# A change to a kernel

A Trainium2 kernel in Tile for eight cores. Each change is traced through the code before it is run; then its result is given, and at the end why.

## The inputs

From the reference program:

~~~python
kernel_name = 'mk_flamingo_gated_d1_seqx_r4_ba1ed9'
~~~

The reference program's inputs, by name, type and shape, before any split over the cores:

~~~text
x: bfloat16 [4, 512, 512]
fside_BxS2xS2_0: bfloat16 [4, 512, 512]
ctx_1024: bfloat16 [4, 512, 256]
g_xattn: bfloat16 [1]
g_ffn: bfloat16 [1]
L0_ffn_gate_w: bfloat16 [16, 512]
L0_ffn_gate_b: bfloat16 [16]
L0_ffn_w1_shared: bfloat16 [512, 352]
L0_ffn_w2_shared: bfloat16 [352, 512]
L0_ffn_w3_shared: bfloat16 [512, 352]
L0_ffn_w1_routed: bfloat16 [16, 512, 352]
L0_ffn_w2_routed: bfloat16 [16, 352, 512]
L0_ffn_w3_routed: bfloat16 [16, 512, 352]
~~~

## The kernel

This version passes the check below.

~~~python
from concourse import mybir
import concourse.bass as bass
from concourse.masks import make_identity
F32 = mybir.dt.float32
BF16 = mybir.dt.bfloat16
FP16 = mybir.dt.float16
I16 = mybir.dt.int16
I32 = mybir.dt.int32
ALU = mybir.AluOpType
ACTF = mybir.ActivationFunctionType
AX = mybir.AxisListType
EPSQ = 1e-6
QMAX = 127.0
RND = 1536.0
NRES = 9
def input_shard_spec():
    ab = ("core_a", "core_b")
    return {
        "x": (ab, None, None),
        "fside_BxS2xS2_0": (ab, None, None),
        "ctx_1024": (ab, None, None),
    }
def rsqrt_newton(nc, pool, x, shape, tag, iters=3):
    i = pool.tile(shape, I32, name=f"{tag}_i")
    y = pool.tile(shape, F32, name=f"{tag}_y")
    u = pool.tile(shape, F32, name=f"{tag}_u")
    nc.vector.tensor_scalar(i[:], x.bitcast(I32), 1, None, ALU.arith_shift_right)
    nc.vector.tensor_scalar(y[:].bitcast(I32), i[:], -1.0, 1597463007.0, ALU.mult, ALU.add)
    for _ in range(iters):
        nc.vector.scalar_tensor_tensor(u[:], y[:], -0.5, y[:], ALU.mult, ALU.mult)
        nc.vector.tensor_tensor(u[:], u[:], x, ALU.mult)
        nc.vector.scalar_tensor_tensor(y[:], u[:], 1.5, y[:], ALU.add, ALU.mult)
    return y
def kernel(tc, ins, outs):
    nc = tc.nc
    V, S, G, T, SP = nc.vector, nc.scalar, nc.gpsimd, nc.tensor, nc.sync
    out = outs[0]
    x, guw, dw = ins["x"], ins["fside_BxS2xS2_0"], ins["ctx_1024"]
    NE, H = 16, 352
    CH = [(0, 128), (128, 128), (256, 96)]
    half = nc.vector.partition_id() % 2
    with (
        tc.sbuf_pool(name="const", bufs=1) as cp,
        tc.sbuf_pool(name="wts", bufs=1) as wp,
        tc.sbuf_pool(name="keep", bufs=1) as kp,
    ):
        xb = kp.tile([128, 4, 512], BF16, name="xb")
        wg = kp.tile([128, 4, 512], BF16, name="wg")
        wd = kp.tile([128, 4, 256], BF16, name="wd")
        for h, q in enumerate((SP, S)):
            q.dma_start(xb[:, 2 * h:2 * h + 2, :], x[0, h * 256:(h + 1) * 256, :].rearrange("(p j) d -> p j d", j=2))
        SP.dma_start(wg[:], guw[0].rearrange("(j p) d -> p j d", p=128))
        S.dma_start(wd[:], dw[0].rearrange("(j p) d -> p j d", p=128))
        gcol = cp.tile([128, 2], BF16, name="gcol")
        SP.dma_start(gcol[:, 0:1], ins["g_xattn"][None, :].to_broadcast([128, 1]))
        SP.dma_start(gcol[:, 1:2], ins["g_ffn"][None, :].to_broadcast([128, 1]))
        gwr = cp.tile([16, 512], BF16, name="gwr")
        SP.dma_start(gwr[:], ins["L0_ffn_gate_w"][:, :])
        gb = cp.tile([128, 16], BF16, name="gb")
        SP.dma_start(gb[:], ins["L0_ffn_gate_b"][None, :].to_broadcast([128, 16]))
        W1, W3, W2 = [], [], []
        def load_expert(pool, e):
            if e == 0:
                s1, s3, s2 = (ins[f"L0_ffn_w{i}_shared"][:, :] for i in (1, 3, 2))
            else:
                s1, s3, s2 = (ins[f"L0_ffn_w{i}_routed"][e - 1] for i in (1, 3, 2))
            w1 = pool.tile([128, 4, H], BF16, name=f"w1_{e}")
            w3 = pool.tile([128, 4, H], BF16, name=f"w3_{e}")
            w2 = pool.tile([128, 3, 512], BF16, name=f"w2_{e}")
            SP.dma_start(w1[:], s1.rearrange("(k p) h -> p k h", p=128))
            SP.dma_start(w3[:], s3.rearrange("(k p) h -> p k h", p=128))
            SP.dma_start(w2[:, 0:2, :], s2[0:256, :].rearrange("(k p) d -> p k d", p=128))
            SP.dma_start(w2[0:96, 2, :], s2[256:352, :])
            W1.append(w1)
            W3.append(w3)
            W2.append(w2)
        for e in range(NRES):
            load_expert(wp, e)
        idf = cp.tile([128, 128], F32, name="idf")
        make_identity(nc, idf[:])
        idb = cp.tile([128, 128], BF16, name="idb")
        idh = cp.tile([128, 128], FP16, name="idh")
        G.tensor_copy(idh[:], idf[:])
        G.tensor_copy(idb[:], idf[:])
        sel = cp.tile([16, 16, 128], BF16, name="sel")
        G.tensor_copy(sel[:], idb[0:16, 0:16].unsqueeze(2).to_broadcast([16, 16, 128]))
        hlf = cp.tile([128, 4], F32, name="hlf")
        G.memset(hlf[:, 0:2], 0.5)
        G.memset(hlf[:, 2:4], -0.5)
        ones = cp.tile([128, 128], FP16, name="ones")
        G.memset(ones[:], 1.0)
        epsc = cp.tile([128, 1], F32, name="epsc")
        V.memset(epsc[:], 1e-5)
        tg = cp.tile([128, 2], F32, name="tg")
        x1 = kp.tile([128, 2, 512], F32, name="x1")
        x2 = kp.tile([128, 2, 512], BF16, name="x2")
        x2T = kp.tile([128, 4, 256], BF16, name="x2T")
        probsT = kp.tile([16, 256], BF16, name="probsT")
        with (
            tc.sbuf_pool(name="s1", bufs=1) as sp,
            tc.psum_pool(name="p1", bufs=1) as pp,
        ):
            def small(n, name, dt=F32):
                return sp.tile([128, n], dt, name=name)
            st = sp.tile([128, 4, 6], F32, name="st")
            mv = sp.tile([128, 4, 2], F32, name="mv")
            sd, rs = small(4, "sd"), small(4, "rs")
            xn = sp.tile([128, 4, 512], FP16, name="xn")
            xa = sp.tile([128, 4, 512], FP16, name="xa")
            wa = sp.tile([128, 4, 512], BF16, name="wa")
            wda = sp.tile([128, 4, 256], BF16, name="wda")
            xm2 = sp.tile([128, 2, 512], FP16, name="xm2")
            xm1 = sp.tile([128, 512], FP16, name="xm1")
            dum = small(1, "dum")
            S.activation(dum[:], epsc[:], ACTF.Sqrt)
            for h in range(2):
                hs = slice(2 * h, 2 * h + 2)
                for j in (2 * h, 2 * h + 1):
                    V.bn_stats(st[:, j, :], xb[:, j, :])
                for j in (2 * h, 2 * h + 1):
                    V.bn_aggr(mv[:, j, :], st[:, j, :])
                S.activation(sd[:, hs], mv[:, hs, 1], ACTF.Sqrt, bias=epsc[:])
                V.reciprocal(rs[:, hs], sd[:, hs])
                for j in (2 * h, 2 * h + 1):
                    V.tensor_scalar(xn[:, j, :], xb[:, j, :], mv[:, j, 0:1], rs[:, j:j + 1], ALU.subtract, ALU.mult)
                V.tensor_scalar(xa[:, hs, :].bitcast(I16), xn[:, hs, :].bitcast(I16), 0x7FFF, None, ALU.bitwise_and)
                V.tensor_tensor(xm2[:, h, :], xa[:, 2 * h, :], xa[:, 2 * h + 1, :], ALU.max)
            V.tensor_tensor(xm1[:], xm2[:, 0, :], xm2[:, 1, :], ALU.max)
            for j in range(4):
                S.activation(wa[:, j, :], wg[:, j, :], ACTF.Abs)
            S.activation(wda[:], wd[:], ACTF.Abs)
            wm2 = sp.tile([128, 2, 512], BF16, name="wm2")
            wm1 = sp.tile([128, 512], BF16, name="wm1")
            V.tensor_tensor(wm2[:], wa[:, 0:2, :], wa[:, 2:4, :], ALU.max)
            V.tensor_tensor(wm1[:], wm2[:, 0, :], wm2[:, 1, :], ALU.max)
            def col_amax_T(m, c, ident, tag):
                ps = pp.tile([128, c, 128], m.dtype, name="ca", tag="ca", bufs=2)
                for k in range(c):
                    T.transpose(ps[:, k, :], m[:, k * 128:(k + 1) * 128], ident)
                am = small(c, f"{tag}_am")
                V.tensor_reduce(am[:], ps[:], axis=AX.X, op=ALU.max)
                return am
            def inv_floor(am, c, tag):
                V.tensor_scalar(am[:], am[:], EPSQ, None, ALU.max)
                iv = small(c, f"{tag}_iv")
                V.reciprocal(iv[:], am[:])
                return iv
            awg = col_amax_T(wm1, 4, idb[:], "wg")
            awgi = inv_floor(awg, 4, "wg")
            axx = col_amax_T(xm1, 4, idh[:], "xx")
            def bcast(col, c, tag):
                ps = pp.tile([128, c * 128], F32, name=f"bc_{tag}", tag="bc", bufs=2)
                for k in range(c):
                    T.transpose(ps[:, k * 128:(k + 1) * 128], col[:, k:k + 1].to_broadcast([128, 128]), idf[:])
                return ps
            r1, s0, s1_, y1_ = (small(4, f"q1_{i}") for i in range(4))
            V.scalar_tensor_tensor(r1[:], axx[:], EPSQ, awgi[:], ALU.max, ALU.mult)
            S.activation(s0[:], r1[:], ACTF.Sqrt)
            V.tensor_scalar(s1_[:], s0[:], EPSQ, None, ALU.max)
            sbp = bcast(s1_, 4, "s1")
            V.reciprocal(y1_[:], s1_[:])
            ybp = bcast(y1_, 4, "y1")
            sb = sp.tile([128, 512], F32, name="sb")
            yb = sp.tile([128, 512], F32, name="yb")
            S.copy(sb[:], sbp[:])
            S.copy(yb[:], ybp[:])
            zc = small(1, "zc")
            V.tensor_scalar(zc[:], s0[:, 0:1], 0.0, None, ALU.min)
            S.activation(tg[:], gcol[:], ACTF.Tanh, bias=zc[:])
            def quant(js, n, src, srca, bsb, bps, mx, iv, dst, by_pool, tag):
                c = n // 128
                m = len(js)
                lo, hi = js[0], js[-1] + 1
                for j in js:
                    scr = sp.tile([128, n], BF16, name="scr", tag="scr", bufs=2)
                    V.tensor_tensor_reduce(scr[:], srca[:, j, :], bps, 1.0, 0.0, ALU.mult, ALU.max, accum_out=mx[:, j:j + 1])
                V.tensor_scalar(mx[:, lo:hi], mx[:, lo:hi], EPSQ, 1.0 / QMAX, ALU.max, ALU.mult)
                V.reciprocal(iv[:, lo:hi], mx[:, lo:hi])
                qi = sp.tile([128, m, n], I16, name="qi", tag="qi", bufs=2)
                q = sp.tile([128, m, n], BF16, name="q", tag="q", bufs=2)
                for i, j in enumerate(js):
                    if j in by_pool:
                        t = sp.tile([128, n], F32, name="t", tag="t", bufs=4)
                        G.tensor_tensor(t[:], src[:, j, :], bsb, ALU.mult)
                        S.mul(qi[:, i, :], t[:], iv[:, j:j + 1])
                    else:
                        V.scalar_tensor_tensor(qi[:, i, :], src[:, j, :], iv[:, j:j + 1], bps, ALU.mult, ALU.mult)
                V.tensor_scalar(q[:], qi[:], QMAX, -QMAX, ALU.min, ALU.max)
                ps = pp.tile([128, c, m * 128], BF16, name="qT", tag="qT", bufs=2)
                for i in range(m):
                    for k in range(c):
                        T.transpose(ps[:, k, i * 128:(i + 1) * 128], q[:, i, k * 128:(k + 1) * 128], idb[:])
                S.copy(dst, ps[:])
            wqT = sp.tile([128, 4, 512], BF16, name="wqT")
            xqT = sp.tile([128, 4, 512], BF16, name="xqT")
            wsc, wiv, xsc, xiv = (small(4, f"sc_{i}") for i in range(4))
            for js in ((0, 1), (2, 3)):
                quant(js, 512, wg, wa, sb[:], sbp[:], wsc, wiv, wqT[:, :, js[0] * 128:(js[1] + 1) * 128], (1, 2, 3), "w")
            for js in ((0, 1), (2, 3)):
                quant(js, 512, xn, xa, yb[:], ybp[:], xsc, xiv, xqT[:, :, js[0] * 128:(js[1] + 1) * 128], (1, 3), "x")
            wscp = bcast(wsc, 4, "wsc")
            wscb = sp.tile([128, 512], F32, name="wscb")
            S.copy(wscb[:], wscp[:])
            dm2 = sp.tile([128, 2, 256], BF16, name="dm2")
            dm1 = sp.tile([128, 256], BF16, name="dm1")
            V.tensor_tensor(dm2[:], wda[:, 0:2, :], wda[:, 2:4, :], ALU.max)
            V.tensor_tensor(dm1[:], dm2[:, 0, :], dm2[:, 1, :], ALU.max)
            awd = col_amax_T(dm1, 2, idb[:], "wd")
            awdi = inv_floor(awd, 2, "wd")
            gwT = sp.tile([128, 4, 16], FP16, name="gwT")
            pg = pp.tile([128, 4, 16], BF16, name="pg", tag="ca", bufs=2)
            for k in range(4):
                T.transpose(pg[:, k, :], gwr[:, k * 128:(k + 1) * 128], idb[0:16, 0:16])
            V.tensor_copy(gwT[:], pg[:])
            psg = pp.tile([128, 16], F32, name="psg", tag="ca", bufs=2)
            for k in range(4):
                T.matmul(psg[:], ones[:], gwT[:, k, :], start=(k == 0), stop=(k == 3))
            gsum = small(16, "gsum")
            V.tensor_copy(gsum[:], psg[:])
            gb5 = sp.tile([128, 2, 16], F32, name="gb5")
            V.tensor_scalar(gb5[:], gb[:].unsqueeze(1).to_broadcast([128, 2, 16]), 0.5, None, ALU.add)
            a = sp.tile([128, 4, 256], F32, name="a")
            am = sp.tile([128, 256], F32, name="am")
            aa = sp.tile([128, 4, 256], F32, name="aa")
            for j in range(4):
                ph = pp.tile([128, 512], F32, name="ph", tag="ph", bufs=2)
                for k in range(4):
                    T.matmul(ph[:], xqT[:, k, j * 128:(j + 1) * 128], wqT[:, k, :], start=(k == 0), stop=(k == 3))
                hh = sp.tile([128, 512], F32, name="hh", bufs=2)
                V.tensor_tensor(hh[:], ph[:], wscb[:], ALU.mult)
                sg = sp.tile([128, 256], F32, name="sg", bufs=2)
                S.activation(sg[:], hh[:, 0:256], ACTF.Silu, scale=xsc[:, j:j + 1])
                V.scalar_tensor_tensor(a[:, j, :], hh[:, 256:512], xsc[:, j:j + 1], sg[:], ALU.mult, ALU.mult)
                S.activation(aa[:, j, :], a[:, j, :], ACTF.Abs)
                if j == 1:
                    V.tensor_tensor(am[:], aa[:, 0, :], aa[:, 1, :], ALU.max)
                elif j > 1:
                    V.tensor_tensor(am[:], aa[:, j, :], am[:], ALU.max)
            axa = col_amax_T(am, 2, idf[:], "xa")
            r2, s2_, y2_ = (small(2, f"q2_{i}") for i in range(3))
            V.scalar_tensor_tensor(r2[:], axa[:], EPSQ, awdi[:], ALU.max, ALU.mult)
            G.tensor_tensor(s2_[:], r2[:], hlf[:, 0:2], ALU.pow)
            V.tensor_scalar(s2_[:], s2_[:], EPSQ, None, ALU.max)
            s2p = bcast(s2_, 2, "s2")
            V.reciprocal(y2_[:], s2_[:])
            y2p = bcast(y2_, 2, "y2")
            sb2 = sp.tile([128, 256], F32, name="sb2")
            S.copy(sb2[:], s2p[:])
            dqT = sp.tile([128, 2, 512], BF16, name="dqT")
            aqT = sp.tile([128, 2, 256], BF16, name="aqT")
            dsc, div = small(4, "dsc"), small(4, "div")
            asc, aiv = small(2, "asc"), small(2, "aiv")
            ao = sp.tile([128, 2, 256], F32, name="ao")
            aoa = sp.tile([128, 2, 256], F32, name="aoa")
            V.tensor_copy(ao[:], a[:, bass.ds(half * 2, 2), :])
            V.tensor_copy(aoa[:], aa[:, bass.ds(half * 2, 2), :])
            quant((0, 1), 256, wd, wda, sb2[:], s2p[:], dsc, div, dqT[:, :, 0:256], (1,), "d")
            quant((2, 3), 256, wd, wda, sb2[:], s2p[:], dsc, div, dqT[:, :, 256:512], (2, 3), "d")
            quant((0, 1), 256, ao, aoa, None, y2p[:], asc, aiv, aqT[:], (), "a")
            dscp = bcast(dsc, 4, "dsc")
            dscb = sp.tile([128, 512], F32, name="dscb")
            S.copy(dscb[:], dscp[:])
            V.tensor_scalar(asc[:], asc[:], tg[:, 0:1], None, ALU.mult)
            st2 = sp.tile([128, 2, 6], F32, name="st2")
            mv2 = sp.tile([128, 2, 2], F32, name="mv2")
            rs2, ve2, hrs, nm2 = small(2, "rs2"), small(2, "ve2"), small(2, "hrs"), small(2, "nm2")
            lg = sp.tile([128, 2, 16], F32, name="lg")
            sc = sp.tile([128, 2, 16], F32, name="sc")
            pls = []
            for j in range(2):
                py = pp.tile([128, 512], F32, name="py", tag="ph", bufs=2)
                for k in range(2):
                    T.matmul(py[:], aqT[:, k, j * 128:(j + 1) * 128], dqT[:, k, :], start=(k == 0), stop=(k == 1))
                yy = sp.tile([128, 512], F32, name="yy", bufs=2)
                V.scalar_tensor_tensor(yy[:], py[:], asc[:, j:j + 1], dscb[:], ALU.mult, ALU.mult)
                V.tensor_tensor(x1[:, j, :], yy[:], xb[:, bass.ds(half * 2 + j, 1), :].rearrange("p a d -> p (a d)"), ALU.add)
                tp = pp.tile([128, 4, 128], F32, name="x1T", tag="qT", bufs=2)
                for k in range(4):
                    T.transpose(tp[:, k, :], x1[:, j, k * 128:(k + 1) * 128], idf[:])
                hi = sp.tile([128, 4, 128], FP16, name="hi", bufs=2)
                lo = sp.tile([128, 4, 128], FP16, name="lo", bufs=2)
                S.copy(hi[:], tp[:])
                V.bn_stats(st2[:, j, :], x1[:, j, :])
                V.tensor_tensor(lo[:], tp[:], hi[:], ALU.subtract)
                V.bn_aggr(mv2[:, j, :], st2[:, j, :])
                pl = pp.tile([128, 16], F32, name="pl", tag="ca", bufs=2)
                for k in range(4):
                    T.matmul(pl[:], hi[:, k, :], gwT[:, k, :], start=(k == 0), stop=False)
                for k in range(4):
                    T.matmul(pl[:], lo[:, k, :], gwT[:, k, :], start=False, stop=(k == 3))
                pls.append(pl)
            V.tensor_scalar(ve2[:], mv2[:, :, 1], 1e-5, None, ALU.add)
            G.tensor_tensor(rs2[:], ve2[:], hlf[:, 2:4], ALU.pow)
            V.tensor_scalar(nm2[:], mv2[:, :, 0], -1.0, None, ALU.mult)
            V.tensor_scalar(hrs[:], rs2[:], 0.5, None, ALU.mult)
            for j in range(2):
                V.scalar_tensor_tensor(lg[:, j, :], gsum[:], nm2[:, j:j + 1], pls[j][:], ALU.mult, ALU.add)
                S.activation(sc[:, j, :], lg[:, j, :], ACTF.Tanh, scale=hrs[:, j:j + 1])
            sc2 = sp.tile([128, 2, 16], F32, name="sc2")
            t8 = sp.tile([128, 2, 8], F32, name="t8")
            ssum = small(2, "ssum")
            probs = sp.tile([128, 2, 16], BF16, name="probs")
            V.scalar_tensor_tensor(sc[:], sc[:], 0.5, gb5[:], ALU.mult, ALU.add)
            for j in range(2):
                V.max(t8[:, j, :], sc[:, j, :])
            V.memset(t8[:, :, 4:8], -3e38)
            for j in range(2):
                V.match_replace(sc2[:, j, :], t8[:, j, :], sc[:, j, :], -3e38)
            V.tensor_reduce(ssum[:], t8[:, :, 0:4], axis=AX.X, op=ALU.add)
            V.tensor_tensor(sc2[:], sc2[:], sc[:], ALU.not_equal)
            V.reciprocal(ssum[:], ssum[:])
            V.tensor_tensor(sc2[:], sc2[:], sc[:], ALU.mult)
            for j in range(2):
                V.tensor_scalar(x2[:, j, :], x1[:, j, :], mv2[:, j, 0:1], rs2[:, j:j + 1], ALU.subtract, ALU.mult)
            ppT = pp.tile([16, 256], BF16, name="ppT", tag="bc", bufs=2)
            for j in range(2):
                V.tensor_scalar(probs[:, j, :], sc2[:, j, :], ssum[:, j:j + 1], None, ALU.mult)
                T.transpose(ppT[:, j * 128:(j + 1) * 128], probs[:, j, :], idb[:])
            V.tensor_copy(probsT[:], ppT[:])
            for j in range(2):
                ps = pp.tile([128, 4, 128], BF16, name="x2p", tag="qT", bufs=2)
                for k in range(4):
                    T.transpose(ps[:, k, :], x2[:, j, k * 128:(k + 1) * 128], idb[:])
                S.copy(x2T[:, :, j * 128:(j + 1) * 128], ps[:])
        fin = kp.tile([128, 2, 512], BF16, name="fin")
        with (
            tc.sbuf_pool(name="wts2", bufs=1, reuse_waits="tile") as wp2,
            tc.sbuf_pool(name="m1", bufs=2) as mp,
            tc.psum_pool(name="pacc", bufs=1) as pa,
            tc.psum_pool(name="ph", bufs=1) as ph_,
        ):
            for e in range(NRES, NE + 1):
                load_expert(wp2, e)
            acc = [pa.tile([128, 512], F32, name=f"acc{j}") for j in range(2)]
            for e in range(NE + 1):
                h1 = ph_.tile([128, 4, 256], F32, name="h1")
                h3 = ph_.tile([128, 4, 256], F32, name="h3")
                for wt, hp in ((W1[e], h1), (W3[e], h3)):
                    for c, (o, m) in enumerate(CH):
                        for k in range(4):
                            T.matmul(hp[0:m, c, :], wt[:, k, o:o + m], x2T[:, k, :], start=(k == 0), stop=(k == 3))
                g = mp.tile([128, 3, 256], BF16, name="g")
                if e == 0:
                    for c, (o, m) in enumerate(CH):
                        sl = mp.tile([128, 256], F32, name="sl")
                        S.activation(sl[0:m], h1[0:m, c, :], ACTF.Silu)
                        V.tensor_tensor(g[0:m, c, :], h3[0:m, c, :], sl[0:m], ALU.mult)
                else:
                    pb = ph_.tile([128, 256], F32, name="pb")
                    T.matmul(pb[:], sel[:, e - 1, :], probsT[:], start=True, stop=True)
                    hc = mp.tile([128, 3, 256], F32, name="hc")
                    for c, (o, m) in enumerate(CH):
                        S.copy(hc[0:m, c, :], h1[0:m, c, :])
                        V.tensor_tensor(hc[0:m, c, :], h3[0:m, c, :], hc[0:m, c, :], ALU.mult)
                        S.activation(hc[0:m, c, :], hc[0:m, c, :], ACTF.Silu)
                        V.tensor_tensor(g[0:m, c, :], pb[0:m, :], hc[0:m, c, :], ALU.mult)
                for j in range(2):
                    for c, (o, m) in enumerate(CH):
                        T.matmul(acc[j][:], g[0:m, c, j * 128:(j + 1) * 128], W2[e][0:m, c, :],
                                 start=(e == 0 and c == 0), stop=(e == NE and c == 2))
            for j in range(2):
                V.scalar_tensor_tensor(fin[:, j, :], acc[j][:], tg[:, 1:2], x1[:, j, :], ALU.mult, ALU.add)
        every_pool = tc.sbuf_pool(name="evp", bufs=1)
        every = every_pool.__enter__().tile([128, 8, 2, 512], BF16, name="every")
        with tc.collective(replica_groups=[list(range(8))], shared_outs=[every[:]], sems=1) as cc:
            (recv,) = cc.sems
            cc.remote_dma_broadcast_einops(every[:], fin[:], remote_sem=recv, repeat="R p j d -> S p R j d")
            cc.wait_inc(recv, 16, acquire=[every[:]])
        SP.dma_start(out[:, :, :].flatten_outer_dims().rearrange("(r p j) d -> p r (j d)", r=8, j=2),
                     every[:].rearrange("p r j d -> p r (j d)"))
        every_pool.__exit__(None, None, None)
~~~

## The check

Each version is built for the chip and then run in the instruction-level simulator with its race detector on. The run must end, and the outputs must be finite and agree with the reference within bounds. A version can fail by a data race, a semaphore race, a deadlock, NaN or inf, wrong values, a read of memory that it has not written, or a refusal by the build. The simulator fills memory that was never written with NaN and refuses most reads of bytes that still belong to an earlier tile. Tile gives a tile its slot at its first write; tiles of one tag take their slots in the order in which the code first writes them, while other ready work may be reordered; a deadlock over slots is found when the kernel is built.

## Change 1, to the kernel above

~~~diff
--- before.py
+++ after.py
@@ -1,6 +1,7 @@
 from concourse import mybir
 import concourse.bass as bass
-from concourse.masks import make_identity
+from concourse import dve_ops
+from concourse.masks import make_identity, make_upper_triangular
 F32 = mybir.dt.float32
 BF16 = mybir.dt.bfloat16
 FP16 = mybir.dt.float16
@@ -12,7 +13,7 @@
 EPSQ = 1e-6
 QMAX = 127.0
 RND = 1536.0
-NRES = 9
+NRES = 10
 def input_shard_spec():
     ab = ("core_a", "core_b")
     return {
@@ -37,16 +38,18 @@
     out = outs[0]
     x, guw, dw = ins["x"], ins["fside_BxS2xS2_0"], ins["ctx_1024"]
     NE, H = 16, 352
-    CH = [(0, 128), (128, 128), (256, 96)]
+    CO = (0, 128, 224)
     half = nc.vector.partition_id() % 2
     with (
         tc.sbuf_pool(name="const", bufs=1) as cp,
         tc.sbuf_pool(name="wts", bufs=1) as wp,
         tc.sbuf_pool(name="keep", bufs=1) as kp,
     ):
-        xb = kp.tile([128, 4, 512], BF16, name="xb")
-        wg = kp.tile([128, 4, 512], BF16, name="wg")
-        wd = kp.tile([128, 4, 256], BF16, name="wd")
+        sp_pool = tc.sbuf_pool(name="s1", bufs=1)
+        sp = sp_pool.__enter__()
+        xb = sp.tile([128, 4, 512], BF16, name="xb")
+        wg = sp.tile([128, 4, 512], BF16, name="wg")
+        wd = sp.tile([128, 4, 256], BF16, name="wd")
         for h, q in enumerate((SP, S)):
             q.dma_start(xb[:, 2 * h:2 * h + 2, :], x[0, h * 256:(h + 1) * 256, :].rearrange("(p j) d -> p j d", j=2))
         SP.dma_start(wg[:], guw[0].rearrange("(j p) d -> p j d", p=128))
@@ -70,7 +73,8 @@
             SP.dma_start(w1[:], s1.rearrange("(k p) h -> p k h", p=128))
             SP.dma_start(w3[:], s3.rearrange("(k p) h -> p k h", p=128))
             SP.dma_start(w2[:, 0:2, :], s2[0:256, :].rearrange("(k p) d -> p k d", p=128))
-            SP.dma_start(w2[0:96, 2, :], s2[256:352, :])
+            G.memset(w2[0:32, 2, :], 0.0)
+            SP.dma_start(w2[32:128, 2, :], s2[256:352, :])
             W1.append(w1)
             W3.append(w3)
             W2.append(w2)
@@ -82,8 +86,14 @@
         idh = cp.tile([128, 128], FP16, name="idh")
         G.tensor_copy(idh[:], idf[:])
         G.tensor_copy(idb[:], idf[:])
-        sel = cp.tile([16, 16, 128], BF16, name="sel")
-        G.tensor_copy(sel[:], idb[0:16, 0:16].unsqueeze(2).to_broadcast([16, 16, 128]))
+        iop = cp.tile([128, 1024], FP16, name="iop")
+        io1 = cp.tile([128, 256], BF16, name="io1")
+        tri = cp.tile([128, 128], BF16, name="tri")
+        oneb = cp.tile([128, 128], BF16, name="oneb")
+        G.memset(oneb[:], 1.0)
+        make_upper_triangular(nc, tri[:], val=1.0, diag=False)
+        G.iota(iop[:], [[1, 1024]], base=1, channel_multiplier=0, allow_small_or_imprecise_dtypes=True)
+        G.iota(io1[:], [[1, 256]], base=1, channel_multiplier=0, allow_small_or_imprecise_dtypes=True)
         hlf = cp.tile([128, 4], F32, name="hlf")
         G.memset(hlf[:, 0:2], 0.5)
         G.memset(hlf[:, 2:4], -0.5)
@@ -95,11 +105,11 @@
         x1 = kp.tile([128, 2, 512], F32, name="x1")
         x2 = kp.tile([128, 2, 512], BF16, name="x2")
         x2T = kp.tile([128, 4, 256], BF16, name="x2T")
-        probsT = kp.tile([16, 256], BF16, name="probsT")
-        with (
-            tc.sbuf_pool(name="s1", bufs=1) as sp,
-            tc.psum_pool(name="p1", bufs=1) as pp,
-        ):
+        r1k = kp.tile([128, 2, 16], F32, name="r1k")
+        cnt = kp.tile([128, 3, 16], I32, name="cnt")
+        k8 = kp.tile([128, 2, 8], F32, name="k8")
+        p8 = kp.tile([128, 2, 8], F32, name="p8")
+        with tc.psum_pool(name="p1", bufs=1) as pp:
             def small(n, name, dt=F32):
                 return sp.tile([128, n], dt, name=name)
             st = sp.tile([128, 4, 6], F32, name="st")
@@ -300,66 +310,176 @@
             t8 = sp.tile([128, 2, 8], F32, name="t8")
             ssum = small(2, "ssum")
             probs = sp.tile([128, 2, 16], BF16, name="probs")
+            ssum = small(2, "ssum")
             V.scalar_tensor_tensor(sc[:], sc[:], 0.5, gb5[:], ALU.mult, ALU.add)
             for j in range(2):
                 V.max(t8[:, j, :], sc[:, j, :])
             V.memset(t8[:, :, 4:8], -3e38)
             for j in range(2):
                 V.match_replace(sc2[:, j, :], t8[:, j, :], sc[:, j, :], -3e38)
-            V.tensor_reduce(ssum[:], t8[:, :, 0:4], axis=AX.X, op=ALU.add)
-            V.tensor_tensor(sc2[:], sc2[:], sc[:], ALU.not_equal)
-            V.reciprocal(ssum[:], ssum[:])
-            V.tensor_tensor(sc2[:], sc2[:], sc[:], ALU.mult)
+            mk = sp.tile([128, 2, 16], BF16, name="mk")
+            V.tensor_tensor(mk[:], sc2[:], sc[:], ALU.not_equal)
+            rk = pp.tile([128, 2, 16], F32, name="rk", tag="ca", bufs=2)
+            cn = pp.tile([128, 16], F32, name="cn", tag="bc", bufs=2)
+            T.matmul(cn[:], oneb[:], mk[:, 0, :], start=True, stop=False)
+            T.matmul(cn[:], oneb[:], mk[:, 1, :], start=False, stop=True)
+            T.matmul(rk[:, 0, :], tri[:], mk[:, 0, :], start=True, stop=True)
+            T.matmul(rk[:, 1, :], oneb[:], mk[:, 0, :], start=True, stop=False)
+            T.matmul(rk[:, 1, :], tri[:], mk[:, 1, :], start=False, stop=True)
+            V.tensor_scalar(cnt[:, 0, :], cn[:], 1.0, None, ALU.max)
+            V.scalar_tensor_tensor(r1k[:], rk[:], 1.0, mk[:], ALU.add, ALU.mult)
+            V.tensor_scalar(cnt[:, 2, :], cn[:], 1.0, 3.0, ALU.max, ALU.mult)
+            cum = small(16, "cum")
+            one16 = small(16, "one16")
+            G.memset(one16[:], 1.0)
+            V.tensor_tensor_scan(cum[:], one16[:], cn[:], 0.0, ALU.mult, ALU.add)
+            V.scalar_tensor_tensor(cnt[:, 1, :], cum[:], 256.0, cn[:], ALU.add, ALU.subtract)
             for j in range(2):
                 V.tensor_scalar(x2[:, j, :], x1[:, j, :], mv2[:, j, 0:1], rs2[:, j:j + 1], ALU.subtract, ALU.mult)
-            ppT = pp.tile([16, 256], BF16, name="ppT", tag="bc", bufs=2)
-            for j in range(2):
-                V.tensor_scalar(probs[:, j, :], sc2[:, j, :], ssum[:, j:j + 1], None, ALU.mult)
-                T.transpose(ppT[:, j * 128:(j + 1) * 128], probs[:, j, :], idb[:])
-            V.tensor_copy(probsT[:], ppT[:])
             for j in range(2):
                 ps = pp.tile([128, 4, 128], BF16, name="x2p", tag="qT", bufs=2)
                 for k in range(4):
                     T.transpose(ps[:, k, :], x2[:, j, k * 128:(k + 1) * 128], idb[:])
                 S.copy(x2T[:, :, j * 128:(j + 1) * 128], ps[:])
+            off = small(16, "off")
+            V.tensor_tensor(off[:], cum[:], cn[:], ALU.subtract)
+            pk = sp.tile([128, 2, 16], F32, name="pk")
+            pr = sp.tile([128, 2, 16], F32, name="pr")
+            V.tensor_reduce(ssum[:], t8[:, :, 0:4], axis=AX.X, op=ALU.add)
+            V.reciprocal(ssum[:], ssum[:])
+            V.tensor_tensor(pr[:], sc[:], mk[:], ALU.mult)
+            V.tensor_scalar(ssum[:], ssum[:], 0.25, None, ALU.mult)
+            for j in range(2):
+                V.tensor_tensor(pk[:, j, :], mk[:, j, :], off[:], ALU.mult)
+                V.tensor_tensor(pk[:, j, :], pk[:, j, :], r1k[:, j, :], ALU.add)
+                V.scalar_tensor_tensor(pk[:, j, :], pr[:, j, :], ssum[:, j:j + 1], pk[:, j, :], ALU.mult, ALU.add)
+                V.max(k8[:, j, :], pk[:, j, :])
+            ki = sp.tile([128, 2, 8], I32, name="ki")
+            V.tensor_copy(ki[:], k8[:])
+            V.tensor_copy(p8[:], ki[:])
+            V.tensor_tensor(pk[:, :, 0:8], k8[:], p8[:], ALU.subtract)
+            V.tensor_copy(k8[:], p8[:])
+            V.tensor_scalar(p8[:], pk[:, :, 0:8], 4.0, None, ALU.mult)
+        sp_pool.__exit__(None, None, None)
         fin = kp.tile([128, 2, 512], BF16, name="fin")
+        YW = 1536
         with (
             tc.sbuf_pool(name="wts2", bufs=1, reuse_waits="tile") as wp2,
             tc.sbuf_pool(name="m1", bufs=2) as mp,
-            tc.psum_pool(name="pacc", bufs=1) as pa,
-            tc.psum_pool(name="ph", bufs=1) as ph_,
+            tc.psum_pool(name="ph", bufs=1) as pp,
         ):
             for e in range(NRES, NE + 1):
                 load_expert(wp2, e)
-            acc = [pa.tile([128, 512], F32, name=f"acc{j}") for j in range(2)]
-            for e in range(NE + 1):
-                h1 = ph_.tile([128, 4, 256], F32, name="h1")
-                h3 = ph_.tile([128, 4, 256], F32, name="h3")
-                for wt, hp in ((W1[e], h1), (W3[e], h3)):
-                    for c, (o, m) in enumerate(CH):
+            yT = mp.tile([128, 4, YW], BF16, name="yT", bufs=1)
+            yn = mp.tile([128, 8, 512], BF16, name="yn", bufs=1)
+            C = mp.tile([128, 8, 256], BF16, name="C", bufs=1)
+            def hbuf():
+                return pp.tile([128, 6, 256], F32, name="h", tag="h", bufs=2)
+            def gbuf(shape=(128, 4, 256), dt=F32):
+                return pp.tile(list(shape), dt, name="g", tag="g", bufs=1)
+            h = hbuf()
+            for i, wt in ((0, W1[0]), (3, W3[0])):
+                for c, o in enumerate(CO):
+                    for k in range(4):
+                        T.matmul(h[:, i + c, :], wt[:, k, o:o + 128], x2T[:, k, :], start=(k == 0), stop=(k == 3))
+            sl = mp.tile([128, 3, 256], F32, name="hc")
+            gs = mp.tile([128, 3, 256], BF16, name="g3")
+            S.activation(sl[:], h[:, 0:3, :], ACTF.Silu)
+            V.tensor_tensor(gs[:], h[:, 3:6, :], sl[:], ALU.mult)
+            acc = gbuf((128, 2, 512))
+            for j in range(2):
+                for c in range(3):
+                    T.matmul(acc[:, j, :], gs[:, c, j * 128:(j + 1) * 128], W2[0][:, c, :], start=(c == 0), stop=(c == 2))
+            for j in range(2):
+                V.scalar_tensor_tensor(x1[:, j, :], acc[:, j, :], tg[:, 1:2], x1[:, j, :], ALU.mult, ALU.add)
+            PE_, ACT_, DVE_ = mybir.EngineType.PE, mybir.EngineType.Activation, mybir.EngineType.DVE
+            _, npe = nc.values_load_multi_w_load_instructions(cnt[0:1, 0, :], engines=[PE_], min_val=1, max_val=256)
+            _, nact = nc.values_load_multi_w_load_instructions(cnt[0:1, 0, :], engines=[ACT_], min_val=1, max_val=256)
+            _, oact = nc.values_load_multi_w_load_instructions(cnt[0:1, 1, :], engines=[ACT_], min_val=256, max_val=1280)
+            _, ndve = nc.values_load_multi_w_load_instructions(cnt[0:1, 0, :], engines=[DVE_], min_val=1, max_val=256)
+            _, nv3 = nc.values_load_multi_w_load_instructions(cnt[0:1, 2, :], engines=[DVE_], min_val=3, max_val=768)
+            rap, rv1, rv3 = {}, {}, {}
+            rp, ra3, ra4, ryi, ryo = {}, {}, {}, {}, {}
+            X, HH = {}, {}
+            def shapes(e):
+                rp[e] = nc.tensor.shape_register(e)
+                nc.tensor.move_shape([rp[e]], [[(1, npe[e])]])
+                ra3[e], ra4[e], ryi[e], ryo[e] = (nc.scalar.shape_register(5 * (e % 4) + i) for i in range(4))
+                rap[e] = nc.scalar.shape_register(5 * (e % 4) + 4)
+                nc.scalar.move_shape([rap[e]], [[(1, nact[e]), (nact[e], 3)]])
+                rv1[e], rv3[e] = (nc.vector.shape_register(2 * (e % 8) + i) for i in range(2))
+                nc.vector.move_shape([rv1[e], rv3[e]], [[(1, nv3[e])], [(1, ndve[e]), (256, 3)]])
+                n = nact[e]
+                nc.scalar.move_shape([ra3[e], ra4[e], ryi[e], ryo[e]],
+                                     [[(1, n), (256, 3)], [(1, n), (256, 4)], [(1, n), (0, 2), (256, 4)],
+                                      [(1, n), (oact[e], 2), (YW, 4)]])
+            def gather(e):
+                P = mp.tile([128, 2, 256], BF16, name="P", bufs=3)
+                for j in range(2):
+                    V.tensor_scalar(P[:, j, :], io1[:], r1k[:, j, e:e + 1], None, ALU.is_equal)
+                g = gbuf()
+                for k in range(4):
+                    for j in range(2):
+                        T.matmul(g[:, k, :].shape_from_register(rp[e]), x2[:, j, k * 128:(k + 1) * 128],
+                                 P[:, j, :].shape_from_register(rp[e]), start=(j == 0), stop=(j == 1))
+                X[e] = mp.tile([128, 4, 256], BF16, name="xg", bufs=2)
+                S.activation(X[e][:].shape_from_register(ra4[e]), g[:].shape_from_register(ra4[e]), ACTF.Copy)
+            def up(e):
+                h = hbuf()
+                for i, wt in ((0, W1[e + 1]), (3, W3[e + 1])):
+                    for c, o in enumerate(CO):
                         for k in range(4):
-                            T.matmul(hp[0:m, c, :], wt[:, k, o:o + m], x2T[:, k, :], start=(k == 0), stop=(k == 3))
-                g = mp.tile([128, 3, 256], BF16, name="g")
-                if e == 0:
-                    for c, (o, m) in enumerate(CH):
-                        sl = mp.tile([128, 256], F32, name="sl")
-                        S.activation(sl[0:m], h1[0:m, c, :], ACTF.Silu)
-                        V.tensor_tensor(g[0:m, c, :], h3[0:m, c, :], sl[0:m], ALU.mult)
-                else:
-                    pb = ph_.tile([128, 256], F32, name="pb")
-                    T.matmul(pb[:], sel[:, e - 1, :], probsT[:], start=True, stop=True)
-                    hc = mp.tile([128, 3, 256], F32, name="hc")
-                    for c, (o, m) in enumerate(CH):
-                        S.copy(hc[0:m, c, :], h1[0:m, c, :])
-                        V.tensor_tensor(hc[0:m, c, :], h3[0:m, c, :], hc[0:m, c, :], ALU.mult)
-                        S.activation(hc[0:m, c, :], hc[0:m, c, :], ACTF.Silu)
-                        V.tensor_tensor(g[0:m, c, :], pb[0:m, :], hc[0:m, c, :], ALU.mult)
+                            T.matmul(h[:, i + c, :].shape_from_register(rp[e]), wt[:, k, o:o + 128],
+                                     X[e][:, k, :].shape_from_register(rp[e]), start=(k == 0), stop=(k == 3))
+                hc = mp.tile([128, 3, 256], F32, name="hc")
+                S.activation(hc[:].shape_from_register(rap[e]), h[:, 0:3, :].shape_from_register(ra3[e]), ACTF.Copy)
+                hf = hc[:].rearrange("p c s -> p (c s)")
+                V.custom_op(dve_ops.TENSOR_MUL_SAT, out=hf.shape_from_register(rv1[e]), in0=h[:, 3:6, :].shape_from_register(rv3[e]),
+                            in1=hf.shape_from_register(rv1[e]), s0=3e38, s1=-3e38)
+                HH[e] = mp.tile([128, 3, 256], BF16, name="g3")
+                S.activation(HH[e][:].shape_from_register(ra3[e]), hc[:].shape_from_register(rap[e]), ACTF.Silu)
+            def down(e):
+                y = gbuf()
+                for k in range(4):
+                    for c in range(3):
+                        T.matmul(y[:, k, :].shape_from_register(rp[e]), W2[e + 1][:, c, k * 128:(k + 1) * 128],
+                                 HH[e][:, c, :].shape_from_register(rp[e]), start=(c == 0), stop=(c == 2))
+                S.activation(yT[:].rearrange("p k (b s) -> p k b s", s=256).shape_from_register(ryo[e]),
+                             y[:].unsqueeze(2).to_broadcast([128, 4, YW // 256, 256]).shape_from_register(ryi[e]), ACTF.Copy)
+            def weights():
                 for j in range(2):
-                    for c, (o, m) in enumerate(CH):
-                        T.matmul(acc[j][:], g[0:m, c, j * 128:(j + 1) * 128], W2[e][0:m, c, :],
-                                 start=(e == 0 and c == 0), stop=(e == NE and c == 2))
-            for j in range(2):
-                V.scalar_tensor_tensor(fin[:, j, :], acc[j][:], tg[:, 1:2], x1[:, j, :], ALU.mult, ALU.add)
+                    Wt = mp.tile([128, 1024], BF16, name="Wt", bufs=2)
+                    for k in range(4):
+                        d = Wt if k == 0 else mp.tile([128, 1024], BF16, name="Wk", bufs=1)
+                        V.tensor_scalar(d[:], iop[:], k8[:, j, k:k + 1], p8[:, j, k:k + 1], ALU.is_equal, ALU.mult)
+                        if k:
+                            V.tensor_tensor(Wt[:], Wt[:], d[:], ALU.add)
+                    cps = gbuf((128, 8, 128), BF16)
+                    for t in range(8):
+                        T.transpose(cps[:, t, :], Wt[:, t * 128:(t + 1) * 128], idb[:])
+                    S.copy(C[:, :, j * 128:(j + 1) * 128], cps[:])
+            shapes(0)
+            gather(0)
+            for e in range(NE):
+                up(e)
+                if e + 1 < NE:
+                    shapes(e + 1)
+                    gather(e + 1)
+                if e:
+                    down(e - 1)
+                if e == 8:
+                    weights()
+            down(NE - 1)
+            acc = gbuf((128, 2, 512))
+            for t in range(8):
+                ps = pp.tile([128, 512], BF16, name="yps", tag="h", bufs=2)
+                for k in range(4):
+                    T.transpose(ps[:, k * 128:(k + 1) * 128], yT[:, k, 256 + t * 128:384 + t * 128], idb[:])
+                (S.copy if t % 2 else V.tensor_copy)(yn[:, t, :], ps[:])
+                for j in range(2):
+                    T.matmul(acc[:, j, :], C[:, t, j * 128:(j + 1) * 128], yn[:, t, :], start=(t == 0), stop=(t == 7))
+            for j in range(2):
+                V.scalar_tensor_tensor(fin[:, j, :], acc[:, j, :], tg[:, 1:2], x1[:, j, :], ALU.mult, ALU.add)
         every_pool = tc.sbuf_pool(name="evp", bufs=1)
         every = every_pool.__enter__().tile([128, 8, 2, 512], BF16, name="every")
         with tc.collective(replica_groups=[list(range(8))], shared_outs=[every[:]], sems=1) as cc:
~~~

### Trace

1. Hunks in order.
   - Imports; `NRES` 9 to 10.
   - `CH` becomes `CO = (0, 128, 224)`.
   - Pool `s1` is entered early and takes `xb`, `wg`, `wd`.
   - `w2` chunk 2: rows 0..31 are memset, rows 32..127 are loaded.
   - `sel` is replaced by `iop`, `io1`, `tri`, `oneb`.
   - `probsT` is replaced by `r1k`, `cnt`, `k8`, `p8`.
   - Routing: `mk`, PSUM tiles `rk` (tag `ca`) and `cn` (tag `bc`), `cum`, `off`, `pk`.
   - Expert phase: PSUM tags `h` (2) and `g` (1), shape registers, `gather`, `up`, `down`, `weights`, final combine.

2. Hidden chunks. Chunk 2 covers columns 224..351 of w1/w3, so its rows 0..31 repeat h 224..255. `G.memset(w2[0:32, 2, :], 0.0)` cancels them, and `s2[256:352, :]` puts 96 rows in 32..127. Row 32 is h 256, so each hidden unit counts once. All of w2 is written, with no NaN left.

3. Moved tiles. The last readers of `xb`, `wg`, `wd` are the `x1` addition, `wscb`/`quant` "w", and `quant` "d". All come before `sp_pool.__exit__`. Pool `s1` closes before `wts2` opens, so the nesting holds. The first `ssum` and `probs` are never written. Under first-write allocation neither holds a slot that blocks the second `ssum`.

4. SBUF in phase 2, bytes per partition.
   - Const: 32+1024+32+512+256+256+2048+512+256+256+32+256+32+32 = 5536, with small tiles rounded to 32.
   - wts: 10 × (2816+2816+3072) = 87040. wts2: 7 × 8704 = 60928.
   - keep: 4096+2048+2048+128+192+64+64+2048 = 10688.
   - m1: yT 12288, yn 8192, C 4096, hc 6144, g3 3072, P 3072, xg 4096, Wt 4096, Wk 2048 = 47104.
   - Sum 211296. The Trainium skill gives about 208 KiB usable, so about 1,500 remain. Tight, but it fits unless something unseen takes space.
   - Phase 1 holds 103264 plus `s1`. Its large tiles come to about 98.8 KB and its small ones to a few KB, so the total is near 205 KB and several KiB clear.

5. PSUM space. Phase 1 uses `ca`, `bc`, `qT`, `ph`, two one-bank slots each: 8. Phase 2: `h` is 6×256×4 = 6144 bytes, 3 banks, twice; `g` is 4096 bytes, 2 banks, once. Total 8. `yps` and `cps` fit inside those slots.

6. Does `start` destroy a neighbour's partial sum? In `rk`, column block 0 finishes before block 1 starts, and the next start clears bits, not data. In `h`, `g` and `y` each 256-column group ends before the next begins. In the final `acc`, j=0 and j=1 are interleaved across t, but each is 512 fp32, its own bank. The skill's hazard of two open groups in one bank does not arise.

7. Ranks. `tri[k, m]` is 1 for k < m, so `rk` is an exclusive rank; tile 1 adds all of tile 0 through `oneb`. `r1k = (rk+1)*mk` is 1..256 if selected, else 0. `io1` holds 1..256, exact in bf16, so an unselected token matches nothing. `match_replace` removes four scores per token, the other four targets being -3e38, so the counts sum to 1024.

8. Slots. `cum` is an inclusive scan and `cnt[:,1,:]` is 256 + cum − cn, at most 1280, matching `max_val=1280`. Can an empty expert break coverage? Its count is clamped to 1, `P` is all zero, and y is zero. Its one column lands on the next expert's first column, which that expert rewrites later on the same engine, or at column 1280 if none follow. The combine reads 256..1279 only, and all 1024 of those are written. Width 1536 holds 1280+1.

9. Packed key. `pk` = off + rank + 1 + 0.25p; unselected entries are 0. With p up to 1 the fraction is at most 0.25, so either rounding or truncation to `ki` gives the slot. Near 1024 the fp32 step of about 1.2e-4, times 4, costs p a few 1e-4 at most. `iop` 1..1024 is exact in fp16. Column s of `Wt` is slot s+1, and yT column 256+s holds that slot, so `C[:, t, …]` and `yn[:, t, :]` agree.

10. Operands. `scalar_tensor_tensor` on `cum` and `cn`, the scan on `one16` and `cn`, and `r1k` on `rk` and `mk` each have one PSUM tensor. GpSimd's additions touch only SBUF. Matmul operands are bf16, and transposes write bf16 in even runs.

11. Shape registers, first trip with count n. `ra4` [(1,n),(256,4)] both reads g and writes X, so matmuls read only columns 0..n−1 just written. `rap` packs hc as 3n contiguous; `rv1` counts `nv3` = 3n over the flat hc; `rv3` reads h as n × 3. Silu reads by `rap` and writes by `ra3`. Every read extent equals its write extent, so no NaN tail enters. The limits 3e38 and −3e38 leave the product unclipped. The inner layout of `TENSOR_MUL_SAT` is not printed.

12. `ryo` [(1,n),(oact,2),(1536,4)]: block b=0 fills columns 0..n−1, a dummy, and b=1 fills from 256+off. Since oact ≥ 256 ≥ n, the blocks do not overlap. `ryi` reads the same 4·2·n elements through step 0.

13. Register reuse. PE has one per expert. ACT sets repeat every four: at e=3, `shapes(4)` takes set 0 while `down(2)` uses set 2, and expert 0 ended with `down(0)` at e=1. DVE sets repeat every eight. In code order no live set is overwritten. The lines that make Tile order `move_shape` against users, or that bound register counts per engine, are not printed.

14. Slot order in the loop. Tag `g` runs acc, g0, g1, g2, y0, g3, y1, …, cps after y7, …, g15, y14, y15, acc. Each is drained by ACT or DVE before the next write, and no drain needs a later `g`. At e=1, up(1) writes HH1 while HH0 is live: two `g3` slots. HH2 waits for down(0), written earlier in the code. The second xg slot frees after up(e−1). At e=15 the gather is skipped, so down(14) and then down(15) follow. No cycle appears.

15. PSUM sharing by two engines: h blocks 2 and 3 share a bank. ACT's copy of 0..2 feeds `hc`, which the DVE multiply of 3..5 reads in place, so data orders them. The other `h` slot is in different banks.

16. Mathematics. Silu(h1·h3) was weighted before W2 and is now weighted after it, which is linear. The shared part enters `x1` with the same `tg`; `fin` adds the routed part. bf16 rounding of y and the weights is comparable to before.

17. Weighing. No fault follows from the printed lines. The riskiest access is the dynamic write to `yT`, closed by counts summing to 1024 and the oact bound. The remaining risk is the margin of about 1,500 bytes, the custom operation and register handling. The forecast is a pass.

Verdict before the run: it passes the check (chance of passing: 72 in 100).

### Result

The version passed the check.

## Why change 1 passed

A near version read memory that it had not written, or went out of bounds:

~~~text
concourse.bass_interp.WorkerFailure: Worker process crashed during simulation: 1 (exit code 1), 2 (exit code 1), 3 (exit code 1), 4 (exit code 1), 5 (exit code 1), 6 (exit code 1), 7 (exit code 1), 8 (exit code 1)
Worker 1 raised RuntimeError: Attempt to read data for psum tensor h_1309 (id: 37) accessed memory that's potentially conflicting with
- x1T_618 (line 286, id: 25)
- x1T_644 (line 286, id: 28)
- x2p_701 (line 338, id: 32)
~~~

From that version to this one (the hunks that bear on the fault; 2 others are left out):

~~~diff
--- before.py
+++ after.py
@@ -328,4 +329,5 @@
             V.tensor_scalar(cnt[:, 0, :], cn[:], 1.0, None, ALU.max)
             V.scalar_tensor_tensor(r1k[:], rk[:], 1.0, mk[:], ALU.add, ALU.mult)
+            V.tensor_scalar(cnt[:, 2, :], cn[:], 1.0, 3.0, ALU.max, ALU.mult)
             cum = small(16, "cum")
             one16 = small(16, "one16")
@@ -395,4 +397,7 @@
             _, nact = nc.values_load_multi_w_load_instructions(cnt[0:1, 0, :], engines=[ACT_], min_val=1, max_val=256)
             _, oact = nc.values_load_multi_w_load_instructions(cnt[0:1, 1, :], engines=[ACT_], min_val=256, max_val=1280)
+            _, ndve = nc.values_load_multi_w_load_instructions(cnt[0:1, 0, :], engines=[DVE_], min_val=1, max_val=256)
+            _, nv3 = nc.values_load_multi_w_load_instructions(cnt[0:1, 2, :], engines=[DVE_], min_val=3, max_val=768)
+            rap, rv1, rv3 = {}, {}, {}
             rp, ra3, ra4, ryi, ryo = {}, {}, {}, {}, {}
             X, HH = {}, {}
@@ -400,5 +405,9 @@
                 rp[e] = nc.tensor.shape_register(e)
                 nc.tensor.move_shape([rp[e]], [[(1, npe[e])]])
-                ra3[e], ra4[e], ryi[e], ryo[e] = (nc.scalar.shape_register(4 * (e % 4) + i) for i in range(4))
+                ra3[e], ra4[e], ryi[e], ryo[e] = (nc.scalar.shape_register(5 * (e % 4) + i) for i in range(4))
+                rap[e] = nc.scalar.shape_register(5 * (e % 4) + 4)
+                nc.scalar.move_shape([rap[e]], [[(1, nact[e]), (nact[e], 3)]])
+                rv1[e], rv3[e] = (nc.vector.shape_register(2 * (e % 8) + i) for i in range(2))
+                nc.vector.move_shape([rv1[e], rv3[e]], [[(1, nv3[e])], [(1, ndve[e]), (256, 3)]])
                 n = nact[e]
                 nc.scalar.move_shape([ra3[e], ra4[e], ryi[e], ryo[e]],
@@ -424,8 +433,10 @@
                                      X[e][:, k, :].shape_from_register(rp[e]), start=(k == 0), stop=(k == 3))
                 hc = mp.tile([128, 3, 256], F32, name="hc")
-                S.activation(hc[:].shape_from_register(ra3[e]), h[:, 0:3, :].shape_from_register(ra3[e]), ACTF.Copy)
-                V.tensor_tensor(hc[:], h[:, 3:6, :], hc[:], ALU.mult)
+                S.activation(hc[:].shape_from_register(rap[e]), h[:, 0:3, :].shape_from_register(ra3[e]), ACTF.Copy)
+                hf = hc[:].rearrange("p c s -> p (c s)")
+                V.custom_op(dve_ops.TENSOR_MUL_SAT, out=hf.shape_from_register(rv1[e]), in0=h[:, 3:6, :].shape_from_register(rv3[e]),
+                            in1=hf.shape_from_register(rv1[e]), s0=3e38, s1=-3e38)
                 HH[e] = mp.tile([128, 3, 256], BF16, name="g3")
-                S.activation(HH[e][:].shape_from_register(ra3[e]), hc[:].shape_from_register(ra3[e]), ACTF.Silu)
+                S.activation(HH[e][:].shape_from_register(ra3[e]), hc[:].shape_from_register(rap[e]), ACTF.Silu)
             def down(e):
                 y = gbuf()
~~~

The easiest place to break was the product in `up(e)`. The matmuls fill `h` only over `shape_from_register(rp[e])`, that is n columns of each 256-column block.

What keeps it right is `V.custom_op(dve_ops.TENSOR_MUL_SAT, ...)`. It reads `h[:, 3:6, :]` through `rv3[e]`, `[(1, ndve[e]), (256, 3)]`, and `hc` packed through `rv1[e]`, whose 3n comes from `cnt[:, 2, :]`. ACT writes and later reads `hc` through `rap[e]`. So every read covers exactly what was written.

The near version had `V.tensor_tensor(hc[:], h[:, 3:6, :], hc[:], ALU.mult)`, which reads all 256 columns of every block. The first `hbuf()`, for the shared expert, is written in full. Expert 0's `h` takes the other `h` slot and fills only n columns; the rest of those bytes still belong to phase-1 tiles. The message says so: reading `h_1309` met `x1T_618`, `x1T_644` and `x2p_701`, all of tag `qT`. That `h_1309` is expert 0's tile is likely; the message gives no expert.

The deciding rule, from the check and the message: most reads of bytes that still belong to an earlier tile are refused.

On a chip. No chip run of this version is shown, and a pass in the simulator leaves that open.

The trace in hindsight. The forecast was right, and step 11 decided it: "Every read extent equals its write extent" is what separates the two versions.

False, neither affecting the outcome:
- Step 3, "`wscb`/`quant` "w"", as readers of the moved tiles: `wscb` is copied from `wscp`; `wg`'s last reader is `quant` "w".
- Step 14, "g15, y14, y15, acc": at e=14 `gather(15)` is followed by `down(13)`, so the order is g15, y13, y14, y15, acc.

Step 9's "p up to 1" rests on the unseen gate bias; steps 11 and 13 left the custom operation's layout and register ordering open. For this check the run settles these doubts, and the margin of about 1,500 bytes of step 4.

To carry over. When matmuls start writing a PSUM tile through a runtime count, check that every later reader of the tile, on each engine, uses the same extent; one full-width elementwise operation reaches an earlier tile's bytes in a reused bank.
